# A change to a kernel

A Trainium2 kernel in Tile for eight cores. Each change is traced through the code before it is run; then its result is given, and at the end why.

## The inputs

From the reference program:

~~~python
kernel_name = 'mk_macaron_d1_jaxref_r8_39ad1c'
~~~

The reference program's inputs, by name, type and shape, before any split over the cores:

~~~text
L0_attn_x: bfloat16 [2, 1024, 128]
L0_attn_Wq: bfloat16 [128, 128]
L0_attn_Wk: bfloat16 [128, 128]
L0_attn_Wv: bfloat16 [128, 128]
L0_attn_Wb: bfloat16 [128, 4]
L0_attn_qc_w: bfloat16 [128, 4]
L0_attn_kc_w: bfloat16 [128, 4]
L0_attn_vc_w: bfloat16 [128, 4]
L0_attn_fir_s: bfloat16 [4, 32, 3]
L0_attn_fir_l: bfloat16 [4, 32, 31]
L0_attn_gW1: bfloat16 [640, 64]
L0_attn_gb1: bfloat16 [64]
L0_attn_gW2: bfloat16 [64, 4]
L0_attn_gb2: bfloat16 [4]
L0_attn_temp: bfloat16 [4]
L0_attn_eps_floor: bfloat16 [4, 4]
L0_attn_onorm_w: bfloat16 [32]
L0_attn_Wo: bfloat16 [128, 128]
L0_ffn_gate_w: bfloat16 [128, 8]
L0_ffn_gate_b: bfloat16 [8]
L0_ffn_w1: bfloat16 [8, 128, 512]
L0_ffn_b1: bfloat16 [8, 512]
L0_ffn_w2: bfloat16 [8, 512, 128]
L0_ffn_b2: bfloat16 [8, 128]
~~~

## The kernel

This version passes the check below. Parts that the changes do not touch are left out, as marked.

~~~python
import contextlib
import ml_dtypes
import numpy as np
import concourse.bass as bass
from concourse.libnrt import CoreAddress, get_dma_mask_from_physical, logical_to_physical_core_id
from concourse import mybir
from concourse.kernels.custom_comms.mesh import tile_mesh_allgather_device
A = mybir.ActivationFunctionType
O = mybir.AluOpType
X = mybir.AxisListType.X
f32 = mybir.dt.float32
bf = mybir.dt.bfloat16
GROUPS = [list(range(8))]
HALO = 33
NT = 256 + HALO
ND = 1
NM = 8 - ND
PDT = f32
def input_shard_spec():
    return {}
def _consts():
    i = np.arange(128)
    ident = np.eye(128)
    jj = i[:, None] % 32
    cc = np.arange(32)[None, :]
    c64 = np.arange(64)[None, :]
    blk = (i[:, None] % 64) // 32 == c64 // 32
# ... lines 28 to 33 left out
    for k in range(384):
        br, kind = k // 96, (k % 96) // 32
        if kind == 0:
            mean[k, br] = 1.0 / 32
        else:
            ind[k, br, kind - 1, :] = 1.0
    ind = ind.reshape(3, 128, 32).transpose(1, 0, 2).reshape(128, 96)
# ... lines 41 to 47 left out
    for e in range(8):
        ee[e, e, :] = 1.0
    p0 = 1.0 * (jj == cc)
    cb = np.concatenate([ident, mmask, amask, p0, headm, ind, mean, sm], 1)
    ce = np.concatenate([ee[:8].reshape(8, 1024), np.tile(np.arange(8)[:, None] / 16.0, (1, 128))], 1)
    cr = np.concatenate([i[:64, None] == i[None, :] % 32, i[:64, None] == i[None, :] % 64], 1)
    cf = np.concatenate([ident, np.tile(np.arange(8)[None] / 16.0, (128, 1))], 1)
# ... lines 55 to 61 left out
def kernel(tc, ins, outs):
# ... lines 63 to 65 left out
    V, S, G, PE, SP = nc.vector, nc.scalar, nc.gpsimd, nc.tensor, nc.sync
# ... lines 67 to 73 left out
    with st:
# ... lines 75 to 77 left out
        def T(shape, dt, name):
            return sb.tile(shape, dt, name=name)
        def PS(name, dt=f32, tag="b", bufs=None):
            bufs = bufs or (3 if tag in "bh" else 2)
            return ps.tile([128, 512 if dt == f32 else 1024], dt, name=name, tag=tag, bufs=bufs)
        def after(i):
            return tc.issue_after(i.ins)
        NCB = cb_np.shape[1]
        NCF = cf_np.shape[1]
# ... lines 87 to 100 left out
        def ldw1(eng, e0, e1):
            eng.dma_start(out=w1[:, e0:e1, :], in_=W1[e0:e1].rearrange("e d h -> d e h"))
        def ldw2(eng, e0, e1):
            eng.dma_start(out=w2[:, e0:e1].rearrange("p e c d -> p e (c d)"), in_=W2[e0:e1].rearrange("e (p c) d -> p e (c d)", c=4))
        pid = SP.partition_id()
        vpid = V.partition_id()
        S.dma_start(out=cf[:], in_=cfd[:, :])
        S.dma_start(out=gwb[:], in_=ins["L0_ffn_gate_w"][:, :])
        S.dma_start(out=b1z[:8, :], in_=ins["L0_ffn_b1"][:, :])
        ldw1(S, 0, 2)
        S.dma_start(out=gbb[:], in_=ins["L0_ffn_gate_b"][:].unsqueeze(0))
        xin = T([128, 3, 128], bf, "xin")
        V.memset(xin[:, 2, :], 0.0)
        SP.dma_start(out=xin[:, 0:2, :], in_=x[bass.ds(pid * 256, 256), :].rearrange("(p n) d -> p n d", p=128))
        SP.dma_start(out=xin[:HALO, 2, :], in_=x[bass.ds(((pid + 7) % 8) * 256 + 223, HALO), :])
        cw = T([128, 3, 4], bf, "cw")
        wqkv = T([128, 3, 128], bf, "wqkv")
        for k, n in enumerate("qkv"):
            SP.dma_start(out=cw[:, k, :], in_=ins["L0_attn_" + n + "c_w"][:, :])
        ldw1(SP, 2, 4)
        for k, n in enumerate("qkv"):
            SP.dma_start(out=wqkv[:, k, :], in_=ins["L0_attn_W" + n][:, :])
        ee = T([128, 9, 128], bf, "ee")
        G.memset(ee[:], 0.0)
        SP.dma_start(out=ee[:8].rearrange("p a b -> p (a b)"), in_=ced[:, :])
        SP.dma_start(out=b2[:8, :], in_=ins["L0_ffn_b2"][:, :])
        ldw1(SP, 4, 8)
        ldw2(SP, 0, 4)
        ldw2(SP, 4, 8)
        cr = T([64, 256], bf, "cr")
        SP.dma_start(out=cb[:], in_=cbd[:, :])
        core = T([128, 8], f32, "core")
        SP.dma_start(out=core[:], in_=cored[bass.ds(pid, 1), :, :].rearrange("o p k -> p (o k)"))
        off = [0]
        def cut(n, rows=128):
            ap = cb[:rows, off[0] : off[0] + n]
            off[0] += n
            return ap
# ... lines 139 to 154 left out
        wb = T([128, 4], bf, "wb")
        SP.dma_start(out=fw[:, 0:3], in_=ins["L0_attn_fir_s"][:, :, :].rearrange("h d k -> (h d) k"))
        SP.dma_start(out=fw[:, 3:34], in_=ins["L0_attn_fir_l"][:, :, :].rearrange("h d k -> (h d) k"))
        gw1x = T([128, 64], bf, "gw1x")
        gw1s = T([128, 3, 64], bf, "gw1s")
        gw1b = T([32, 4, 64], bf, "gw1b")
        gW1 = ins["L0_attn_gW1"]
        SP.dma_start(out=gw1s[:], in_=gW1[128:512, :].rearrange("(n p) k -> p n k", p=128))
        SP.dma_start(out=gw1b[:], in_=gW1[512:640, :].rearrange("(r d) k -> d r k", d=32))
        SP.dma_start(out=gw2s[:], in_=ins["L0_attn_gW2"][:, :])
        SP.dma_start(out=cr[:], in_=crd[:, :])
        SP.dma_start(out=rowb[:, 0:64], in_=ins["L0_attn_gb1"][:].unsqueeze(0))
        SP.dma_start(out=rowb[:, 64:68], in_=ins["L0_attn_gb2"][:].unsqueeze(0))
        SP.dma_start(out=rowb[:, 68:72], in_=ins["L0_attn_temp"][:].unsqueeze(0))
        SP.dma_start(out=rowb[:, 72:88], in_=ins["L0_attn_eps_floor"][:, :].rearrange("h r -> (h r)").unsqueeze(0))
        SP.dma_start(out=rowb[:, 88:120], in_=ins["L0_attn_onorm_w"][:].unsqueeze(0))
        SP.dma_start(out=gw1x[:], in_=gW1[0:128, :])
        SP.dma_start(out=wb[:], in_=ins["L0_attn_Wb"][:, :])
        wo = T([128, 128], bf, "wo")
        SP.dma_start(out=wo[:], in_=ins["L0_attn_Wo"][:, :])
        eps5 = T([128, 1], f32, "eps5")
        V.memset(eps5[:], 1e-5)
# ... lines 177 to 190 left out
        def dum(n, N=512, tag="b"):
            pwm = PS("pwm", tag=tag)
            for _ in range(n):
                i = PE.matmul(pwm[:, 0:N], lhsT=hot[:, 0:128], rhs=hot[:, 0:N], start=True, stop=True)
            return i
# ... lines 196 to 233 left out
        def ffn(nm, xt, nt, acc, fin=None, mid=None):
            C_ = [0, 128, 256][:nt]
            N = 256 + (HALO if nt == 3 else 0)
            M = 128 * nt
            f1 = nt == 3
            B8 = [128, nt, 8]
            ptr = PS(nm + "ptr", bf if f1 else f32, tag="g")
            xf = T([128, M], f32, nm + "xf")
            pl = PS(nm + "pl", tag="g")
# ... lines 243 to 246 left out
            def tr(t):
                PE.transpose(ptr[:, C_[t] : C_[t] + 128], xt[:, t, :], identb[:] if f1 else identf)
            def gate(t):
                PE.matmul(pl[:, 8 * t : 8 * t + 8], lhsT=xf[:, C_[t] : C_[t] + 128], rhs=gw[:], start=True, stop=True)
            def norm(t):
                V.tensor_scalar(xq[:, t, :], xt[:, t, :], mv[:, t, 0:1], rs[:, t : t + 1], op0=O.subtract, op1=O.mult)
                P = min(128, N - C_[t])
                PE.transpose(ptq[:, C_[t] : C_[t] + P], xq[:P, t, :], identb[:P, :P])
            def logit(t):
                V.scalar_tensor_tensor(lg[:, t, :], pl[:, 8 * t : 8 * t + 8], rs[:, t : t + 1], gb[:], op0=O.mult, op1=O.add)
# ... lines 257 to 259 left out
            if f1:
# ... lines 261 to 298 left out
                dum(3)
            else:
                mv, rs = layernorm(nm, [(xt[:, t, :], 128) for t in range(nt)], nt)
                with after(lnp[-1]):
# ... lines 303 to 327 left out
            for c in range(4):
                if c == 3:
                    if f1:
                        dum(2, tag="h")
                        folds1(0)
                        folds1(1)
                    else:
                        dum(3, 256, tag="h")
                    for t in range(nt):
# ... lines 337 to 350 left out
            def mask(e):
                V.scalar_tensor_tensor(xm[:, e, :], pmk[:, :N], (ND + e) / 16.0, xb[:], op0=O.is_equal, op1=O.mult)
            for e in range(2):
                mask(e)
            for c in range(4):
                p1m.append(PS(nm + "p1m", tag="b" if c < 3 else "h"))
                PE.matmul(p1m[c][:, :N], lhsT=b1c[:, c, :], rhs=selT[:, :N], start=True, stop=False)
            den = T(B8, f32, nm + "den")
# ... lines 359 to 399 left out
            def accum(p2s, ts, e0, e1):
                for e in range(e0, e1):
                    for p2, t in zip(p2s, ts):
                        ap = p2[:, 128 * (e - e0) : 128 * (e - e0) + 128]
                        if t == 1 and e in ((1, 2, 3) if f1 else (1, 2, 3, 4)):
                            yh = sb.tile([128, 128], f32, name=nm + "yh", tag="yh", bufs=4)
# ... lines 406 to 408 left out
                            side.append(yh)
                        else:
                            dst = fin if fin is not None and e == 7 else acc
                            V.scalar_tensor_tensor(dst[:, t, :], ap, wg[:, t, e : e + 1], acc[:, t, :], op0=O.mult, op1=O.add)
            pb2 = PS(nm + "pb2", tag="g")
            p2 = PS(nm + "p2", tag="h")
# ... lines 415 to 421 left out
            for k, (a, b) in enumerate(((1, 3), (3, 5), (5, 7), (7, 8))):
                tags = (["h", "g"], ["b"] * 2, ["h"] * 2, ["b"] * 2)[k]
                q = [PS(nm + "p2", tag=tags[t]) for t in range(2)]
                tt = (1, 0) if k == 2 and not f1 else (0, 1)
                for c, t in [(c, t) for c in range(4) for t in range(2)] if k == 0 else [(c, t) for t in tt for c in range(4)]:
                    PE.matmul(q[t][:, 0 : 128 * (b - a)], lhsT=h[:, c, C_[t] : C_[t] + 128], rhs=w2[:, a:b, c, :], start=c == 0, stop=c == 3)
                if k == 2 and f1:
# ... lines 429 to 472 left out
        def folds0():
            for k in range(3):
                G.tensor_tensor(dg[:, 4 * k : 4 * k + 4], identb[:].unsqueeze(1).broadcast_to([128, 4, 128]), cw[:, k, :].unsqueeze(2).broadcast_to([128, 4, 128]), op=O.mult)
        cwx = T([128, 3, 512], bf, "cwx")
        def folds1(k):
            pk = PS("pfold", tag="h")
            PE.matmul(pk[:], lhsT=ones, rhs=dg[:, 4 * k : 4 * k + 4, :].rearrange("p a b -> p (a b)"), start=True, stop=True)
            S.activation(cwx[:, k, :], pk[:], A.Copy)
            G.tensor_tensor(wf[:, :, k, :], cwx[:, k, :].rearrange("p (a b) -> p a b", a=4), wqkv[:, k, :].unsqueeze(1).broadcast_to([128, 4, 128]), op=O.mult)
        def foldfd(a, b):
            G.tensor_tensor(fd[:, a:b], identb[:].unsqueeze(1).broadcast_to([128, b - a, 128]), fw[:, a:b].unsqueeze(2).broadcast_to([128, b - a, 128]), op=O.mult)
        wse = T([32, 64], bf, "wse")
        wde = T([4, 2, 64], bf, "wde")
        def folds2r():
            G.tensor_copy(rowd[:, 0, :].rearrange("p (a b) -> p a b", a=2), rowb[:, 0:64].unsqueeze(1).broadcast_to([1, 2, 64]))
            G.tensor_copy(rowd[:, 1, :].rearrange("p (a b) -> p a b", a=4), rowb[:, 88:120].unsqueeze(1).broadcast_to([1, 4, 32]))
            G.tensor_copy(gw1d[:], gw1x[:].unsqueeze(1).broadcast_to([128, 2, 64]))
# ... lines 490 to 508 left out
        def folds2a():
            pst, pso = pss_
            S.activation(wse[:], pst[:32, 256:320], A.Copy)
            S.activation(wde[:].rearrange("p a b -> p (a b)"), pst[:4, 320:448], A.Copy)
            S.activation(wbm[:], pst[:, 0:256].rearrange("p (a b) -> p a b", a=4), A.Copy)
            S.activation(sm4[:, 0:30], pso[:, 0:30], A.Copy)
        def folds2e():
            V.tensor_scalar(rt[:], sm4[:, 4:8], 0.2, 10.0, op0=O.max, op1=O.min)
            V.reciprocal(rt[:], rt[:])
            G.tensor_tensor(wbd[:, 3], wbm[:, 3:4, :].broadcast_to([128, 4, 64]), headm.unsqueeze(2).broadcast_to([128, 4, 64]), op=O.mult)
# ... lines 519 to 533 left out
        def mid0():
            folds0()
        def mid2():
            folds2r()
            foldfd(8, 17)
            foldfd(17, 26)
            foldfd(26, 34)
        def mid1():
            foldfd(0, 8)
        with tc.manual_schedule(engines={mybir.EngineType.PE, mybir.EngineType.Pool, mybir.EngineType.DVE}):
# ... lines 544 to 550 left out
            xnb = T([128, 3, 128], bf, "xnb")
            pa = PS("pa", bf)
            pah = PS("pah", bf)
            xT = T([128, NT], bf, "xT")
            for t in range(2):
                V.tensor_scalar(xnb[:, t, :], x1[:, t, :], mv[:, t, 0:1], rs[:, t : t + 1], op0=O.subtract, op1=O.mult)
                PE.transpose(pa[:, 128 * t : 128 * t + 128], xnb[:, t, :], ident)
            V.tensor_scalar(xnb[:HALO, 2, :], xh, mv[:HALO, 2, 0:1], rs[:HALO, 2:3], op0=O.subtract, op1=O.mult)
            PE.transpose(pah[:, 0:HALO], xnb[:HALO, 2, :], ident[:HALO, :HALO])
            dum(1)
            V.tensor_copy(xT[:, HALO:].rearrange("c (p n) -> c n p", n=2), pa[:, 0:256].rearrange("c (n p) -> c n p", n=2))
            V.tensor_scalar(xT[:, 0:HALO], pah[:, 0:HALO], core[:, 0:1], None, op0=O.mult)
            folds2e()
        def hold(ap):
            pwm = PS("pwm")
            n = ap.shape[-1]
            PE.matmul(pwm[:, 0:n], lhsT=identf, rhs=ap, start=True, stop=True)
        def zero(p, n):
            PE.matmul(p[:, 0:n], lhsT=warm[:, 0:128], rhs=warm[:, 0:n], start=True, stop=False, skip_group_check=True)
        def hb(ap):
            return ap.unsqueeze(2).broadcast_to([128, 4, 32])
        def hv(ap):
            return ap.rearrange("p (h d) -> p h d", h=4)
        def hv2(ap):
            return ap.rearrange("p t (h d) -> p t h d", h=4)
        def hb2(ap):
            return ap.unsqueeze(3).broadcast_to([128, 2, 4, 32])
        H4 = [slice(32 * h, 32 * h + 32) for h in range(4)]
        DG = [(r, (r + k) % 4) for k in range(4) for r in range(4)]
        with tc.manual_schedule(engines={mybir.EngineType.PE, mybir.EngineType.DVE, mybir.EngineType.Activation, mybir.EngineType.Pool}):
            NV = NT - 3
# ... lines 582 to 612 left out
            def fir(n):
                for j in range(taps[0], min(34, taps[0] + n)):
                    if j < 3:
                        PE.matmul(pf[:, 0:256], lhsT=fd[:, j, :], rhs=vT[:, 28 + j : 284 + j], start=j == 0, stop=j == 2)
                    else:
                        PE.matmul(pf[:, 256:512], lhsT=fd[:, j, :], rhs=vT[:, j - 3 : j + 253], start=j == 3, stop=j == 33)
                taps[0] = min(34, taps[0] + n)
# ... lines 620 to 646 left out
            for q, src in enumerate((kn, kb)):
# ... lines 648 to 650 left out
                if not q:
                    S.activation(kkT[:, q].rearrange("p b c -> p (b c)"), pk[:, 0:256], A.Copy)
                else:
                    V.tensor_copy(kkT[:, q].rearrange("p b c -> p (b c)"), pk[:, 0:256])
            fir(3)
            def xpand(E, dst, src):
                E.tensor_tensor(dst, src.unsqueeze(2).broadcast_to([128, 4, 4, 32]), headm.unsqueeze(1).unsqueeze(3).broadcast_to([128, 4, 4, 32]), op=O.mult)
            stt = T([128, 2, 4, 2, 4], f32, "stt")
            G.memset(stt[:], 1.0)
# ... lines 660 to 666 left out
            for h in range(4):
# ... lines 668 to 678 left out
                if h == 0:
                    zc = T([128, 2, 2, 64], bf, "zc")
                    S.activation(zc[:], pgv, A.Copy)
                    G.tensor_tensor(z0[:, :, :, h, :], zc[:], mm, op=O.mult)
                else:
                    V.tensor_tensor(z0[:, :, :, h, :], pgv, mm, op=O.mult)
            for t in range(2):
# ... lines 686 to 696 left out
            def gatmm(h):
                pgat[h] = PS("pgat", tag="b" if h else "h")
                for t in range(2):
                    PE.matmul(pgat[h][:, 128 * t : 128 * t + 128], lhsT=kkT[H4[h], 0, t, :], rhs=qT[H4[h], t, :], start=True, stop=True, tile_position=(32 * h, 0))
            def gat(h):
                pav = pgat[h][:, 0:256].rearrange("p (t d) -> p t d", t=2)
                V.tensor_tensor(amx[:, :, h, :], pav, amask.unsqueeze(1).broadcast_to([128, 2, 128]), op=O.mult)
# ... lines 704 to 708 left out
            for k in range(5):
                if k < 4:
                    for t in range(2):
# ... lines 712 to 714 left out
                        pmv = pm[:, 0:512].rearrange("p (a h d) -> p a h d", a=2, h=4)
                        for a in range(2 if k < 3 else 1):
                            for h in range(4):
                                for r in range(2):
# ... lines 719 to 721 left out
                        elif t == 0:
                            V.tensor_copy(zn[:], pmv)
                        else:
                            S.activation(zn[:], pmv, A.Copy)
                for t in range(2):
# ... lines 727 to 730 left out
                    if t == 0 and k == 4:
                        V.tensor_copy(yb[t][k + 1][:], pyv[t])
                    else:
                        S.activation(yb[t][k + 1][:], pyv[t], A.Copy)
                if k < 4:
# ... lines 736 to 748 left out
            for t in range(2):
# ... lines 750 to 752 left out
                if t == 0:
                    V.tensor_scalar(an[t][:].rearrange("p a b -> p (a b)"), pA[:, 0:128], -1.0, None, op0=O.mult)
                else:
                    al = S.activation(an[t][:].rearrange("p a b -> p (a b)"), pA[:, 0:128], A.Copy, scale=-1.0)
            pw_ = PS("pw_")
# ... lines 758 to 784 left out
            def red(t, k):
                src = (bsq, br)[k][:, t, 0:2, :].rearrange("p r (h d) -> p r h d", h=4)
                V.tensor_reduce(stt[:, t, 0:2, k, :], src, axis=X, op=(O.add, O.max)[k])
# ... lines 788 to 791 left out
                PE.matmul(pSv[:, t, 0:32], lhsT=ident, rhs=p0, start=False, stop=False, skip_group_check=True)
            for r in range(4):
                for t in range(2):
                    for h in range(4):
                        PE.matmul(pSv[H4[h], t, 32:64], lhsT=knx[:, t, h, r, :], rhs=uw[t][:, h, 0, :], start=False, stop=False, skip_group_check=True)
                for t in range(2):
                    for h in range(4):
                        if r == 0:
                            PE.matmul(pSv[H4[h], t, 0:32], lhsT=an[t][H4[h], r, :], rhs=p0[H4[h], :], start=False, stop=False, tile_position=(32 * h, 32 * h), skip_group_check=True)
                        else:
                            PE.matmul(pSv[H4[h], t, :], lhsT=an[t][H4[h], r, :], rhs=sk[r][H4[h], t, :], start=False, stop=r == 3, tile_position=(32 * h, 32 * h), skip_group_check=True)
                V.tensor_copy(sk[r + 1][:], pSv)
                n = 2 if r < 3 else 1
                G.tensor_tensor(sbd[r + 1][:, 0:n], sk[r + 1][:, 0:n, 32:64].unsqueeze(2).broadcast_to([128, n, 4, 32]), headm.unsqueeze(1).unsqueeze(3).broadcast_to([128, n, 4, 32]), op=O.mult)
                fill(r)
                if r == 0:
                    for t in range(2):
                        for k in range(2):
                            PE.transpose(pbr[:, 256 * t + 128 * k : 256 * t + 128 * k + 128], brT[:, k, 128 * t : 128 * t + 128], ident)
                    S.activation(br[:, :, 0:2, :], pbr[:, 0:512].rearrange("p (t k c) -> p t k c", t=2, k=2), A.Copy)
                    S.activation(bsq[:, :, 0:2, :], br[:, :, 0:2, :], A.Square)
                if r == 1:
                    V.tensor_tensor(qh[:].rearrange("p a b -> p (a b)"), qT[:].rearrange("p a b -> p (a b)"), pw_[:, 0:256], op=O.subtract)
                if r == 2:
                    red(0, 1)
            s4 = sk[4]
            p1T = T([128, 32], bf, "p1T")
            V.transpose(p1T[:], s4[:, 1, 0:32])
            pmsg = PS("pmsg")
            zero(pmsg, 64)
            PE.matmul(pmsg[:, 32:64], lhsT=ident, rhs=s4[:, 1, 32:64], start=False, stop=False, skip_group_check=True)
            for h in range(4):
                PE.matmul(pmsg[H4[h], 0:32], lhsT=s4[H4[h], 0, 0:32], rhs=p1T[H4[h], :], start=False, stop=True, tile_position=(32 * h, 32 * h), skip_group_check=True)
                PE.matmul(pmsg[H4[h], 32:64], lhsT=p1T[H4[h], :], rhs=s4[H4[h], 0, 32:64], start=False, stop=True, tile_position=(32 * h, 32 * h), skip_group_check=True)
            mine = T([128, 64], bf, "mine")
            V.tensor_copy(mine[:], pmsg[:, 0:64])
            red(1, 1)
            red(0, 0)
            red(1, 0)
            V.tensor_scalar(stt[:, :, :, 0, :], stt[:, :, :, 0, :], 1.0 / 32, 1e-8, op0=O.mult, op1=O.max)
            tile_mesh_allgather_device(tc, ev[:, 3:11, :], mine[:], "R P F -> S P R F", replica_groups=GROUPS)
            prt = PS("prt")
            prv = prt[:, 0:256].rearrange("p (t c) -> p t c", t=2)
            for t in (1, 0):
                PE.matmul(prv[:, t, 0:32], lhsT=ident, rhs=qh[:, t, 0:32], start=True, stop=True)
            for t in (1, 0):
                for r in range(1, 4):
                    for h in range(4):
                        PE.matmul(prv[H4[h], t, H4[r]], lhsT=sk[r][H4[h], t, 0:32], rhs=qh[H4[h], t, H4[r]], start=True, stop=True, tile_position=(32 * h, 32 * h))
            rT = T([128, 2, 128], bf, "rT")
            r1b = T([128, 128], bf, "r1b")
            S.activation(r1b[:], prv[:, 1, :], A.Copy)
            S.activation(rT[:, 0, :], prv[:, 0, :], A.Copy)
            for t in range(2):
                for r in range(1, 4):
                    PE.matmul(ptk[H4[r], t, :], lhsT=qh[:, t, H4[r]], rhs=sbd[r][:, t].rearrange("p a b -> p (a b)"), start=False, stop=False, skip_group_check=True)
            for t in range(2):
                for r in range(1, 4):
                    PE.matmul(pot_[:, t, H4[r]], lhsT=sbd[r][:, t].rearrange("p a b -> p (a b)"), rhs=qh[:, t, H4[r]], start=False, stop=False, skip_group_check=True)
            s4q = sbd[4][:, 0].rearrange("p a b -> p (a b)")
            PE.matmul(pot_[:, 1, :], lhsT=s4q, rhs=r1b[:], start=False, stop=False, skip_group_check=True)
            PE.matmul(ptk[:, 1, :], lhsT=r1b[:], rhs=s4q, start=False, stop=False, skip_group_check=True)
            pr1 = PS("pr1")
            for h in range(4):
                PE.matmul(pr1[H4[h], 0:128], lhsT=s4[H4[h], 0, 0:32], rhs=r1b[H4[h], :], start=True, stop=True, tile_position=(32 * h, 32 * h))
            S.activation(rT[:, 1, :], pr1[:, 0:128], A.Copy)
            S.activation(stt[:, :, :, 0, :], stt[:, :, :, 0, :], A.Sqrt)
            for r, hf in ((0, 0), (0, 1), (1, 0)):
                PE.matmul(pg_[hf], lhsT=wbd[:, r, 2 * hf : 2 * hf + 2, :].rearrange("p a b -> p (a b)"), rhs=brT[:, r, :], start=False, stop=False, skip_group_check=True)
            pss = PS("pss")
            for t in range(2):
                PE.transpose(pss[:32, 128 * t : 128 * t + 128], stt[:, t].rearrange("p a b c -> p (a b c)"), identf)
            PE.matmul(pg_[1], lhsT=wbd[:, 1, 2:4, :].rearrange("p a b -> p (a b)"), rhs=brT[:, 1, :], start=False, stop=False, skip_group_check=True)
            stT = T([32, 256], bf, "stT")
            S.activation(stT[:], pss[:32, 0:256], A.Copy)
            def wstm(hf):
                PE.matmul(pg_[hf], lhsT=wst[:, 2 * hf : 2 * hf + 2, :].rearrange("p a b -> p (a b)"), rhs=stT[:], start=False, stop=False, skip_group_check=True)
            em = T([128, 3, 64], bf, "em")
            V.tensor_tensor(em[:], ev[:, bass.ds(vpid, 3), :], core[:, 1:4].unsqueeze(2).broadcast_to([128, 3, 64]), op=O.mult)
            sj = em[:, 0, 32:64]
            for j in range(2):
                px = PS("px")
                PE.matmul(px[:, 0:32], lhsT=ident, rhs=em[:, j + 1, 32:64], start=True, stop=False, skip_group_check=True)
                for h in range(4):
                    PE.matmul(px[H4[h], 0:32], lhsT=em[H4[h], j + 1, 0:32], rhs=sj[H4[h]], start=False, stop=True, tile_position=(32 * h, 32 * h), skip_group_check=True)
                if j == 0:
                    sn = T([128, 32], bf, "sin0")
                    V.tensor_copy(sn[:], px[:, 0:32])
                    sj = sn[:]
                wstm(j)
            sbd_in = T([128, 4, 32], bf, "sbd_in")
            V.tensor_tensor(sbd_in[:], px[:, 0:32].unsqueeze(1).broadcast_to([128, 4, 32]), headm.unsqueeze(2).broadcast_to([128, 4, 32]), op=O.mult)
            sinb = sbd_in[:].rearrange("p a b -> p (a b)")
            PE.matmul(po[:, 0:256], lhsT=sinb, rhs=rT[:].rearrange("p a b -> p (a b)"), start=False, stop=True, skip_group_check=True)
            for t in range(2):
                PE.matmul(ptk[:, t, :], lhsT=rT[:, t, :], rhs=sinb, start=False, stop=True, skip_group_check=True)
            sqT = T([128, 256], bf, "sqT")
            i = S.activation(sqT[:], po[:, 0:256], A.Square)
            S.activation(brT[:, 2, :], po[:, 0:256], A.Copy)
            mxd = T([128, 2, 4], f32, "mxd")
            V.tensor_reduce(mxd[:], hv2(ptk), axis=X, op=O.max)
            psd = PS("psd")
            PE.matmul(psd[:4, 0:256], lhsT=headm, rhs=sqT[:], start=True, stop=True)
            sdr = T([4, 256], f32, "sdr")
            i = S.activation(sdr[:], psd[:4, 0:256], A.Sqrt, scale=1.0 / 32)
            S.preload_act_table(A.Gelu)
            pmx = PS("pmx")
            for t in range(2):
                PE.transpose(pmx[:4, 128 * t : 128 * t + 128], mxd[:, t, :], identf)
            V.tensor_scalar(sdm[:4, :], sdr[:], 1e-4, None, op0=O.max)
            V.tensor_copy(sdm[32:36, :], pmx[:4, 0:256])
            for hf in range(2):
                PE.matmul(pg_[hf], lhsT=wbd[:, 2, 2 * hf : 2 * hf + 2, :].rearrange("p a b -> p (a b)"), rhs=brT[:, 2, :], start=False, stop=False, skip_group_check=True)
            for hf in range(2):
                PE.matmul(pg_[hf], lhsT=wsd[:, 2 * hf : 2 * hf + 2, :].rearrange("p a b -> p (a b)"), rhs=sdm[:], start=False, stop=True, skip_group_check=True)
            hm = T([128, 2, 256], bf, "hm")
            for hf in range(2):
                S.activation(hm[:, hf, :], pg_[hf], A.Gelu, bias=gb1)
            S.activation(br[:, :, 2, :], ptk, A.Copy)
            plg = PS("plg")
            PE.matmul(plg[:, 0:32], lhsT=onesf[:], rhs=b2t[0:1].rearrange("p a b -> p (a b)").unsqueeze(1).broadcast_to([1, 2, 16]), start=True, stop=False, skip_group_check=True)
            for t in range(2):
                for hf in range(2):
                    PE.matmul(plg[:, 16 * t + 8 * hf : 16 * t + 8 * hf + 8], lhsT=hm[:, hf, 128 * t : 128 * t + 128], rhs=gw2bd[:, hf].rearrange("p a b -> p (a b)"), start=False, stop=True, skip_group_check=True)
            dum(6)
            l = T([128, 8, 4], f32, "l")
            lp = plg[:, 0:32].rearrange("p (h r) -> p h r", r=4)
            mx = T([128, 8], f32, "mx")
            def b4(ap):
                return ap.unsqueeze(2).broadcast_to([128, 8, 4])
            V.tensor_reduce(mx[:], lp, axis=X, op=O.max)
            V.tensor_tensor(l[:], lp, b4(mx[:]), op=O.subtract)
            th = T([128, 8, 4], f32, "th")
            i = S.activation(th[:], l[:], A.Tanh, scale=0.5)
            S.preload_act_table(A.Sqrt)
            den = T([128, 8, 4], f32, "den")
            V.tensor_scalar(den[:], th[:], -1.0, 1.0, op0=O.mult, op1=O.add)
            V.reciprocal(den[:], den[:])
            ex = T([128, 8, 4], f32, "ex")
            V.scalar_tensor_tensor(ex[:], th[:], 1.0, den[:], op0=O.add, op1=O.mult)
            sx = T([128, 8], f32, "sx")
            V.tensor_reduce(sx[:], ex[:], axis=X, op=O.add)
            hold(sx[:])
            dum(4)
            fs = T([128, 8, 4], f32, "fs")
            V.tensor_tensor(fs[:].rearrange("p (t h) r -> p t h r", t=2), flr[:].rearrange("p (a b) -> p a b", a=4).unsqueeze(1).broadcast_to([128, 2, 4, 4]), sx[:].rearrange("p (t h) -> p t h", t=2).unsqueeze(3).broadcast_to([128, 2, 4, 4]), op=O.mult)
            V.tensor_tensor(ex[:], ex[:], fs[:], op=O.max)
            ws = T([128, 8], f32, "ws")
            we = T([128, 8], f32, "we")
            om = T([128, 2, 4, 128], f32, "om")
            oo = T([128, 2, 128], f32, "oo")
            ot = T([128, 2, 2, 128], f32, "ot")
            o2 = T([128, 2, 128], f32, "o2")
            os_ = T([128, 2, 4], f32, "os")
            onn = T([128, 2, 128], bf, "onn")
            pot = PS("pot", bf)
            oT = T([128, 256], bf, "oT")
            pat = PS("pat")
            x2 = T([128, 2, 128], f32, "x2")
            def wmul(E, t, r0, r1):
                n = r1 - r0
                wv = ex[:, 4 * t : 4 * t + 4, r0:r1].rearrange("p h r -> p r h").unsqueeze(3).broadcast_to([128, n, 4, 32])
                E.tensor_tensor(om[:, t, r0:r1, :].rearrange("p r (h d) -> p r h d", h=4), br[:, t, r0:r1, :].rearrange("p r (h d) -> p r h d", h=4), wv, op=O.mult)
            wmul(G, 1, 0, 2)
            wmul(V, 0, 0, 4)
            wmul(V, 1, 2, 4)
            V.tensor_tensor(ot[:, 0], om[:, 0, 0:2, :], om[:, 0, 2:4, :], op=O.add)
            G.tensor_tensor(ot[:, 1, 0, :], om[:, 1, 0, :], om[:, 1, 1, :], op=O.add)
            V.tensor_tensor(ot[:, 1, 1, :], om[:, 1, 2, :], om[:, 1, 3, :], op=O.add)
            V.tensor_tensor(oo[:, 0, :], ot[:, 0, 0, :], ot[:, 0, 1, :], op=O.add)
            V.tensor_tensor(oo[:, 1, :], ot[:, 1, 0, :], ot[:, 1, 1, :], op=O.add)
            V.tensor_reduce(ws[:], ex[:], axis=X, op=O.add)
            V.scalar_tensor_tensor(we[:], ws[:], 1e-5, ws[:], op0=O.mult, op1=O.mult)
            hold(oo[:, 0, 0:8])
            dum(4)
            for t in range(2):
                S.activation(o2[:, t, :], oo[:, t, :], A.Square)
                V.tensor_reduce(os_[:, t, :], hv(o2[:, t, :]), axis=X, op=O.add)
            V.scalar_tensor_tensor(os_[:].rearrange("p a b -> p (a b)"), os_[:].rearrange("p a b -> p (a b)"), 1.0 / 32, we[:], op0=O.mult, op1=O.add)
            S.activation(os_[:], os_[:], A.Sqrt)
            hold(os_[:].rearrange("p a b -> p (a b)"))
            dum(2, 256)
            osr = T([128, 2, 4], f32, "osr")
            V.reciprocal(osr[:], os_[:])
            for t in range(2):
                V.tensor_tensor(hv(onn[:, t, :]), hv(oo[:, t, :]), hb(osr[:, t, :]), op=O.mult)
                PE.transpose(pot[:, 128 * t : 128 * t + 128], onn[:, t, :], ident)
            dum(2, 256)
            V.tensor_copy(oT[:], pot[:, 0:256])
            for n in range(2):
                PE.matmul(pat[:, 128 * n : 128 * n + 128], lhsT=oT[:].rearrange("c (p n) -> c n p", n=2)[:, n, :], rhs=wop[:], start=True, stop=True)
            dum(3, 256)
            for n in range(2):
                V.tensor_tensor(x2[:, n, :], pat[:, 128 * n : 128 * n + 128], x1[:, n, :], op=O.add)
        x3 = T([128, 2, 128], f32, "x3")
        fin = T([128, 2, 128], bf, "fin")
        with tc.manual_schedule(engines={mybir.EngineType.PE, mybir.EngineType.DVE}):
            ffn("f2", x2, 2, x3, fin)
        fing = T([128, 8, 256], bf, "fing")
        G.memset(fing[:], 0.0)
        fsrc = fin[:].rearrange("p a b -> p (a b)")
        with tc.collective(replica_groups=GROUPS, shared_outs=[fing[:]], sems=1) as cc:
            (recv,) = cc.sems
            for arm in tc.SwitchCoreId([mybir.EngineType.Pool], n=128):
                rank = arm.logical % 8
                base = arm.logical - rank
                dst = logical_to_physical_core_id(base)
                to = CoreAddress.from_physical(dst)
                cc.remote_dma(fing[:, rank, :], fsrc, remote_sem=recv, pid=to.pnc, routing_id=to.rid, dma_engine_mask=get_dma_mask_from_physical(arm.pa.phys, dst))
                if rank == 0:
                    inc = sum(get_dma_mask_from_physical(logical_to_physical_core_id(base + r), dst).bit_count() for r in range(8))
                    cc.wait_inc(recv, inc, acquire=[fing[:]])
        ov = out.rearrange("(r p n) d -> p r (n d)", r=8, p=128)
        for k in range(4):
            (SP if k % 2 else S).dma_start(out=ov[:, 2 * k : 2 * k + 2, :], in_=fing[:, 2 * k : 2 * k + 2, :])
~~~

## The check

Each version is built for the chip and then run in the instruction-level simulator with its race detector on. The run must end, and the outputs must be finite and agree with the reference within bounds. A version can fail by a data race, a semaphore race, a deadlock, NaN or inf, wrong values, a read of memory that it has not written, or a refusal by the build. The simulator fills memory that was never written with NaN and refuses most reads of bytes that still belong to an earlier tile. Tile gives a tile its slot at its first write; tiles of one tag take their slots in the order in which the code first writes them, while other ready work may be reordered; a deadlock over slots is found when the kernel is built.

## Change 1, to the kernel above

~~~diff
--- before.py
+++ after.py
@@ -989,7 +989,9 @@
             ffn("f2", x2, 2, x3, fin)
         fing = T([128, 8, 256], bf, "fing")
         G.memset(fing[:], 0.0)
+        ov = out.rearrange("(r p n) d -> p r (n d)", r=8, p=128)
         fsrc = fin[:].rearrange("p a b -> p (a b)")
+        SP.dma_start(out=ov[:, 0, :], in_=fsrc)
         with tc.collective(replica_groups=GROUPS, shared_outs=[fing[:]], sems=1) as cc:
             (recv,) = cc.sems
             for arm in tc.SwitchCoreId([mybir.EngineType.Pool], n=128):
@@ -997,10 +999,11 @@
                 base = arm.logical - rank
                 dst = logical_to_physical_core_id(base)
                 to = CoreAddress.from_physical(dst)
-                cc.remote_dma(fing[:, rank, :], fsrc, remote_sem=recv, pid=to.pnc, routing_id=to.rid, dma_engine_mask=get_dma_mask_from_physical(arm.pa.phys, dst))
-                if rank == 0:
+                if rank:
+                    cc.remote_dma(fing[:, rank, :], fsrc, remote_sem=recv, pid=to.pnc, routing_id=to.rid, dma_engine_mask=get_dma_mask_from_physical(arm.pa.phys, dst))
+                else:
                     inc = sum(get_dma_mask_from_physical(logical_to_physical_core_id(base + r), dst).bit_count() for r in range(8))
+                    cc.wait_entry_barrier(synchronizes=[fing[:]])
                     cc.wait_inc(recv, inc, acquire=[fing[:]])
-        ov = out.rearrange("(r p n) d -> p r (n d)", r=8, p=128)
-        for k in range(4):
-            (SP if k % 2 else S).dma_start(out=ov[:, 2 * k : 2 * k + 2, :], in_=fing[:, 2 * k : 2 * k + 2, :])
+        for E, a, b in ((SP, 1, 4), (S, 4, 8)):
+            E.dma_start(out=ov[:, a:b, :], in_=fing[:, a:b, :])
~~~

### Trace

1. The hunks, in order.
- `ov` is defined earlier; the view itself is unchanged.
- New `SP.dma_start(out=ov[:, 0, :], in_=fsrc)` reads `fin` in SBUF and writes output block 0 in DRAM.
- `cc.remote_dma(...)` into `fing[:, rank, :]` now runs only under `if rank:`, so rank 0 no longer issues it.
- Rank 0's arm keeps `inc = sum(... for r in range(8))`, gains `cc.wait_entry_barrier(synchronizes=[fing[:]])`, and keeps `cc.wait_inc(recv, inc, acquire=[fing[:]])`.
- The four output copies of two blocks become SP on blocks 1..3 and S on blocks 4..7. No PSUM bank or pool tag changes.

2. New copy of block 0. `fsrc` is `fin[:].rearrange("p a b -> p (a b)")`, [128, 256] bf16, and `ov[:, 0, :]` is [128, 256]. Is `fin` written first? `ffn("f2", x2, 2, x3, fin)` passes it as `fin`, and `dst = fin if fin is not None and e == 7 else acc` writes `dst[:, t, :]`. Parts of `accum` are left out, but this line is printed, and the old remote send read the same bytes. Tile orders the read after the write. Shapes match, and a plain copy from SP is legal by the queue that issues it. No cast arises in the changed part, since the old copies moved the bf16 `fing` into the same `ov`.

3. Output coverage. Block 0 comes from `fsrc`, blocks 1, 2, 3 from SP and 4, 5, 6, 7 from S: eight blocks, none twice. Could two of these DMAs collide in DRAM? Their ranges on dim `r` are 0, 1..3 and 4..7, which are disjoint. On rank 0, `fing[:, 0, :]` stays zero from `G.memset(fing[:], 0.0)` and is no longer copied out, so the missing self-send costs no data there. On ranks 1 to 7 block 0 now holds that rank's own `fin`, where `fing` formerly gave zeros; whether those outputs are compared is not printed.

4. Senders of `recv`, by hand. Every remote send targets `dst = logical_to_physical_core_id(base)`, the rank 0 core.
- Logical 0: rank 0, base 0. `if rank:` is false, so there is no send.
- Logical 1: rank 1, one send to `fing[:, 1, :]` with mask m1.
- Logical 4: rank 4, one send with mask m4.
- Logical 7: rank 7, one send with mask m7.

The increments on rank 0's `recv` therefore come from seven sends. With b(r) the bit count of rank r's mask, they total b(1)+...+b(7).

5. The wait. `inc` sums `get_dma_mask_from_physical(logical_to_physical_core_id(base + r), dst).bit_count()` for r = 0..7, which is b(0)+b(1)+...+b(7). The r = 0 term is the mask from rank 0's core to itself. Before the change, rank 0 issued a send with exactly that mask, since `arm.pa.phys` and `dst` name the same core there, and its increments made up that term.

6. Could b(0) be zero, so that the totals still agree? The old self-send was the only writer of `fing[:, 0, :]` apart from the zero memset, and block 0 of the output was copied from it. An empty engine mask would have left zeros in block 0 of a version that passes, so at least one engine was named and b(0) is at least 1. Could each send raise `recv` by more than its bit count, leaving slack? The old wait would then have been met before all eight sends landed, with `acquire=[fing[:]]` claiming bytes not yet there, and that version passes under the race detector. The Trainium skill's page "DMA: Bandwidth & Descriptors" describes the same accounting for local DMAs: the participating engines each post a +1 after their own data, and only the full count means everything has landed. So the semaphore stops b(0) below the wait's threshold.

7. Does anything else supply b(0)? `wait_entry_barrier(synchronizes=[fing[:]])` names no `recv` and no amount; it concerns rank 0's entry with the shared tile. The printed call gives no increment on `recv`, and `sems=1` leaves only that one semaphore. The new SP copy carries no remote semaphore. No missing contributor appears in the changed region.

8. What follows from the wait. On rank 0 the Pool queue sits at `wait_inc`. The two output copies read `fing`, which that wait acquires, so they cannot start and rank 0 cannot finish. Ranks 1 to 7 send and then copy their own `fing`.

9. Weighing. Step 5's shortfall holds on every schedule, since it is a count and not a timing. The block 0 contents on ranks 1 to 7 are only a possible value difference, and they would be judged after the run ends. The builder might refuse the unmatched count, but no printed line shows such a check. The forecast is a hang: rank 0 waits for the increments of a send to itself that no core issues any more.

Verdict before the run: it deadlocks (chance of passing: 4 in 100).

### Result

The version deadlocked.

~~~text
concourse.bass_interp.DeadlockException: Deadlock detected!
 Core 0 deadlocked waiting for Sem102 (collective_1_88), sem=80 is_ge 96 in instruction I-3791
 Core 0 deadlocked waiting for Sem97 (barrier_Pool_Activation_PE_DVE_SP_release), sem=0 is_ge 1 in instruction I-3394
~~~

## Trying a fix

Step 5 found this. On core 0, Sem102 stands at 80 against 96, and the missing 16 is b(0), the self-send that `if rank:` removed. The sum for `inc` must start at rank 1. The Sem97 line shows another engine-barrier wait left unmet behind it.

~~~diff
--- before.py
+++ after.py
@@ -1003,5 +1003,5 @@
                     cc.remote_dma(fing[:, rank, :], fsrc, remote_sem=recv, pid=to.pnc, routing_id=to.rid, dma_engine_mask=get_dma_mask_from_physical(arm.pa.phys, dst))
                 else:
-                    inc = sum(get_dma_mask_from_physical(logical_to_physical_core_id(base + r), dst).bit_count() for r in range(8))
+                    inc = sum(get_dma_mask_from_physical(logical_to_physical_core_id(base + r), dst).bit_count() for r in range(1, 8))
                     cc.wait_entry_barrier(synchronizes=[fing[:]])
                     cc.wait_inc(recv, inc, acquire=[fing[:]])
~~~

With `range(1, 8)` the threshold becomes 80, exactly what the seven remaining sends deliver, so the wait ends only when all seven blocks have landed. Block 0 comes from `fsrc`. Remaining risks are the new entry barrier on rank 0 and the contents of block 0 on ranks 1 to 7, if those outputs are compared. The deadlock hid the second, but neither shows a fault in the printed lines. Chance of passing: 90 in 100.

The patched version passed the check.

The run confirms that the declared count must leave out rank 0's own term; the patched version was not run on a chip. The patch cures the fault, because the count now equals what the seven senders supply, and every block that they send is still waited for. It gives up nothing of the change: the self-send stays removed. The pass also settles both risks that the forecast named, as far as the check tests them.

## Why change 1 failed

The rule comes from the tools: `cc.wait_inc` by default executes nothing itself. Later reads and writes of the buffer in `acquire=[fing[:]]` wait for the declared count, and so does the kernel's end. Before the change, the self-send supplied rank 0's term.

A chip should hang too (not run): the Trainium skill's page "Debugging Trainium Hangs" lists unsatisfiable semaphore waits as a cause.

The trace in hindsight. Steps 4 to 6 decided it.

Step 8 is false in "the Pool queue sits at `wait_inc`": the call only declares the count and holds no engine. What stalls is the later reads of `fing`, which the step's next sentence has right.

Step 7's reading of `wait_entry_barrier` as adding nothing to `recv` was a guess from its arguments; the pass with the seven senders' count supports it.

Step 3's doubt, block 0 on ranks 1 to 7 holding that rank's own `fin`, applies to the patched version as well and does not fail the check. Step 9's doubt that the build might refuse the count is settled: the failing version was built and ran.

To carry over. When a change removes one sender's remote DMA to a semaphore, recompute the count declared in `cc.wait_inc` over the senders that remain, including any send from a core to itself.
